# A change to a kernel

A Trainium2 kernel in raw Bass. Each change is traced through the code before it is run; then its result is given, and at the end why.

## The inputs

The reference program's inputs, by name, type and shape:

~~~text
x: float32 [128, 64, 128]
ctx_1024: float32 [128, 64, 128]
L0_xattn_Wk_w: float32 [128, 128]
L0_xattn_Wk_b: float32 [128]
L0_xattn_Wq_w: float32 [128, 128]
L0_xattn_Wq_b: float32 [128]
L0_xattn_Wv_w: float32 [128, 128]
L0_xattn_Wv_b: float32 [128]
L0_xattn_Wo_w: float32 [128, 128]
L0_xattn_Wo_b: float32 [128]
L0_ffn_qweights: int32 [6, 128, 128]
L0_ffn_scales: float32 [6, 128, 8]
L0_ffn_biases: float32 [6, 128]
L0_ffn_lora_a: float32 [6, 32, 128]
L0_ffn_lora_b: float32 [6, 128, 32]
L0_ffn_ln_gamma: float32 [3, 128]
L0_ffn_ln_beta: float32 [3, 128]
~~~

## The kernel

This version passes the check below. Parts that the changes do not touch are left out, as marked.

~~~python
from contextlib import ExitStack
import concourse.bass as bass
from concourse import mybir
F32 = mybir.dt.float32
F16 = mybir.dt.float16
BF16 = mybir.dt.bfloat16
I32 = mybir.dt.int32
ALU = mybir.AluOpType
ACT = mybir.ActivationFunctionType
AX_X = mybir.AxisListType.X
BATCH, SEQ, D = 128, 64, 128
HEADS = 16
DH = D // HEADS
TOKENS = BATCH * SEQ
P = 128
TILE = P
CHUNK = 512
TPC = CHUNK // TILE
NCHUNK = TOKENS // CHUNK
PPC = CHUNK // (2 * SEQ)
GROUPS = 4
SLOTS = HEADS // GROUPS
ROWS_PER_SLOT = DH * 2 * 2
GROUP = 16
NSC = D // GROUP
RANK = 32
NLIN = 6
NBLK = 3
EPS = 1e-5
SCALE = 1.0 / (DH ** 0.5)
STACK_DMAS = SLOTS + 2
ROW_BQ, ROW_BK, ROW_BV, ROW_BO = 0, 1, 2, 3
ROW_BL = 4
ROW_GAMMA = ROW_BL + NLIN
ROW_BETA = ROW_GAMMA + NBLK
NROWS = ROW_BETA + NBLK
BIAS_ROWS = [ROW_BV, ROW_BO, ROW_BL, ROW_BL + 2, ROW_BL + 4]
STAGES = 8
EARLY = {13: (0,), 14: (1, 2), 16: (3, 4)}
FIRST_STEP = 5
def build(nc, x, ctx_in, wk, bk, wq, bq, wv, bv, wo, bo, qw, qs, qb, la, lb, gamma, beta, out):
# ... lines 42 to 45 left out
    q_dram = nc.dram_tensor("q_parts", [NCHUNK, P, 2, 2 * CHUNK], F16, kind="Internal").ap()
    k_dram = nc.dram_tensor("k_parts", [NCHUNK, P, 2, CHUNK], F16, kind="Internal").ap()
    with ExitStack() as es:
        def sb(name, shape, dt=F32):
            return es.enter_context(nc.sbuf_tensor(name, shape, dt))
        def ps(name, shape, dt=F32):
            return es.enter_context(nc.psum_tensor(name, shape, dt))
        def sem(name):
            return es.enter_context(nc.semaphore(name))
        ident = sb("ident", [P, P])
# ... lines 56 to 63 left out
        la_in = [sb("la_in0", [P, P]), sb("la_in1", [2 * RANK, P])]
# ... lines 65 to 77 left out
        w_deq = sb("w_deq", [P, NLIN, P])
        w_eff = sb("w_eff", [P, NLIN, P])
        lb_t = [sb("lb_t0", [P, P]), sb("lb_t1", [2 * RANK, P])]
        lin_t = sb("lin_t", [P, NLIN, P])
        x_all = sb("x_all", [P, NCHUNK, TPC, D])
# ... lines 83 to 87 left out
        rstd = sb("rstd", [P, TPC])
        nmr = sb("nmr", [P, TPC])
        xln = sb("xln", [P, TPC, D])
# ... lines 91 to 115 left out
        bank = [score_ps[0][:, 0:CHUNK], score_ps[0][:, CHUNK:], score_ps[1][:, 0:CHUNK], score_ps[1][:, CHUNK:],
                att_ps[:, :], wo_ps[:, :], work0[:, :], work1[:, :]]
# ... lines 118 to 124 left out
        s_split = sem("s_split")
        s_tr = sem("s_tr")
        s_wready = sem("s_wready")
        s_pick = sem("s_pick")
        s_deq = sem("s_deq")
        s_lbt_ps = sem("s_lbt_ps")
        s_lbt = sem("s_lbt")
        s_lora = sem("s_lora")
        s_weff = sem("s_weff")
        s_lint_ps = sem("s_lint_ps")
        s_lint = sem("s_lint")
# ... lines 136 to 142 left out
        s_nmr = sem("s_nmr")
        s_xln = sem("s_xln")
        s_xln_ps = sem("s_xln_ps")
# ... lines 146 to 178 left out
        def live(c):
            return not isinstance(c, int) or 0 <= c < NCHUNK
        def some(count):
            return not isinstance(count, int) or count > 0
        def query0(pair, b):
            return 256 * (pair // 2) + SEQ * (pair % 2) + TILE * b
        def chunks(eng, body, step):
            for c in range(-3, 2):
                body(c, c % 2, c // 2)
            with eng.Fori(1, 6) as i:
                body(2 * i, 0, i)
                body(2 * i + 1, 1, i)
            for c in range(12, NCHUNK + 2):
                body(c, c % 2, c // 2)
                for t in EARLY.get(c, ()):
                    step(t, t % 2)
        def steps(eng, body):
            for t in range(FIRST_STEP, 8):
                body(t, t % 2)
            with eng.Fori(4, 8) as i:
                body(2 * i, 0)
                body(2 * i + 1, 1)
            for t in range(16, NCHUNK + STAGES - 1):
                body(t, t % 2)
        def first_layer_bank(v, t):
            return bank[6] if isinstance(t, int) and t == 2 else bank[3 - v]
        def transpose_bank(v, t):
            return bank[3] if isinstance(t, int) and t < FIRST_STEP else (None, bank[5], bank[4], bank[3])[v]
        def second_layer_bank(v, t):
            return bank[6] if isinstance(t, int) and t < FIRST_STEP else (None, bank[4], bank[3], bank[6])[v]
        block = es.enter_context(nc.Block())
        @block.sync
        def _(sp):
            sp.dma_start(x_all[:, 0, :, :], x_t[0]).then_inc(s_xin[0], 16)
            for k, src in (("q", wq), ("k", wk)):
                sp.dma_start(w_in[k][:, :], src).then_inc(s_qk_load, 16)
            sp.dma_start(ctx_sb[0][:, :, :], ctx_t[0]).then_inc(s_ctxin[0], 16)
            for r, src in ((ROW_BQ, bq), (ROW_BK, bk), (ROW_BV, bv), (ROW_BO, bo)):
                sp.dma_start(rows[r:r + 1, :], src.rearrange("(a n) -> a n", a=1)).then_inc(s_row_load, 16)
            sp.dma_start(rows[ROW_BL:ROW_BL + NLIN, :], qb).then_inc(s_row_load, 16)
            sp.dma_start(rows[ROW_GAMMA:ROW_GAMMA + NBLK, :], gamma).then_inc(s_row_load, 16)
            sp.dma_start(rows[ROW_BETA:ROW_BETA + NBLK, :], beta).then_inc(s_row_load, 16)
            sp.dma_start(x_all[:, 1, :, :], x_t[1]).then_inc(s_xin[1], 16)
            for k, src in (("v", wv), ("o", wo)):
                sp.dma_start(w_in[k][:, :], src).then_inc(s_vo_load, 16)
            def chunk(c, par, half):
                if isinstance(c, int) and c == -2:
                    sp.dma_start(x_all[:, 2:4, :, :], x_pt[:, 2:4, :, :]).then_inc(s_xin[2], 16)
                    sp.dma_start(qw_in[:, :, :], qw.rearrange("l o d -> o l d")).then_inc(s_fload, 16)
                    sp.dma_start(qs_in[:, :, :], qs.rearrange("l o s -> o l s")).then_inc(s_fload, 16)
                    la_rows = la.rearrange("l r d -> (l r) d")
                    sp.dma_start(la_in[0][:, :], la_rows[0:P, :]).then_inc(s_fload, 16)
                    sp.dma_start(la_in[1][:, :], la_rows[P:, :]).then_inc(s_fload, 16)
                    sp.dma_start(lb_in[:, :, :], lb.rearrange("l o r -> o l r")).then_inc(s_fload, 16)
                if live(c + 2):
                    sp.wait_ge(s_q_lo, c + 3)
                    sp.dma_start(q_dram[c + 2], parts[par][:, 0, :, :].rearrange("f l t -> f (l t)").unsqueeze(1)
                                 .broadcast_to([P, 2, 2 * CHUNK])).then_inc(s_q_out, 16)
                if live(c + 4):
                    if live(c + 2):
                        sp.wait_ge(s_ctx_ps, c + 3)
                    sp.dma_start(ctx_sb[par][:, :, :], ctx_t[c + 4]).then_inc(s_ctxin[par], 16)
                    if not isinstance(c, int) or c >= 0:
                        sp.dma_start(x_all[:, c + 4, :, :], x_t[c + 4]).then_inc(s_xnext[par], 16)
                if live(c + 2):
                    if live(c):
                        sp.wait_ge(s_scores, PPC * (c + 1))
                    sp.wait_ge(s_k_lo, c + 3)
                    sp.dma_start(k_dram[c + 2], parts[par][:, 1, :, :]).then_inc(s_k_out, 16)
                    if isinstance(c, int) and c < 0:
                        sp.wait_ge(s_const, c + 8)
                    sp.wait_ge(s_q_out, 16 * (c + 3))
                    src = q_dram[c + 2].rearrange("(g s j) a (l t) -> s (j a l) g t", g=GROUPS, s=SLOTS, l=2)
                    for s in range(SLOTS):
                        r = ROWS_PER_SLOT * s
                        sp.dma_start(q_stack[par][r:r + ROWS_PER_SLOT, :, s, :], src[s]).then_inc(s_stack[par], 16)
                    sp.wait_ge(s_k_out, 16 * (c + 3))
                    src = k_dram[c + 2].rearrange("(g r) l t -> (r l) g t", g=GROUPS)
                    for a in range(2):
                        sp.dma_start(k_stack[par][a:P:2, :, :], src).then_inc(s_stack[par], 16)
            def step(t, par):
                k = t - 7
                if live(k):
                    sp.wait_ge(p_out, k + 1)
                    sp.dma_start(out_t[k], x_all[:, k, :, :]).then_inc(s_store, 16)
            chunks(sp, chunk, step)
            steps(sp, step)
            sp.wait_ge(s_store, 16 * NCHUNK)
        @block.gpsimd
        def _(pool):
            nc.gpsimd.memset(ident[:, :], 0.0).then_inc(s_const, 1)
            pool.wait_ge(s_const, 1)
            nc.gpsimd.affine_select(out=ident[:, :], in_=ident[:, :], compare_op=ALU.not_equal, fill=1.0, base=0,
# ... lines 272 to 274 left out
            def chunk(c, par, half):
                if isinstance(c, int) and c == -2:
                    nc.gpsimd.memset(bias3[:, :], 0.0).then_inc(s_const, 1)
                    nc.gpsimd.memset(wo_split[:, :, :, :], 0.0).then_inc(s_const, 1)
                    nc.gpsimd.memset(q_stack[0][:, :, :, :].bitcast(F32), 0.0).then_inc(s_const, 1)
                if isinstance(c, int) and c == -1:
                    nc.gpsimd.memset(q_stack[1][:, :, :, :].bitcast(F32), 0.0).then_inc(s_const, 1)
                    for i in range(2):
                        nc.gpsimd.memset(v_diag[i][:, :], 0.0).then_inc(s_const, 1)
                for p in range(PPC):
                    n = PPC * c + p
                    mc = c - (p == 0)
                    if live(mc):
                        m = n - 1
                        pool.wait_ge(s_rz, m + 1)
                        e = probs[(p - 1) % 4]
                        nc.gpsimd.tensor_tensor(e[:, :, :], e[:, :, :],
                                                rz[(p - 1) % 4][:, :].unsqueeze(1).broadcast_to([P, HEADS, SEQ]),
                                                ALU.mult).then_inc(s_probs, 1)
                    if p == 1 and live(c + 3):
                        pool.wait_ge(s_stats, c + 4)
                        if some(c + 3):
                            pool.wait_ge(s_xln, c + 3)
                        nc.gpsimd.tensor_tensor(rstd[:, :], veps[:, :], minus_half[:, 0:TPC], ALU.pow).then_inc(s_rstd, 1)
                        pool.wait_ge(s_rstd, c + 4)
                        nc.gpsimd.tensor_tensor(nmr[:, :], negmean[:, :], rstd[:, :], ALU.mult).then_inc(s_nmr, 1)
            def norm_scales(b, lo, hi, count):
                pool.wait_ge(p_st[b], count)
                nc.gpsimd.tensor_tensor(rs2[b][:, lo:hi], ve2[b][:, lo:hi], minus_half[:, lo:hi],
                                        ALU.pow).then_inc(p_rs[b], 1)
                pool.wait_ge(p_rs[b], count)
                nc.gpsimd.tensor_tensor(nmr2[b][:, lo:hi], nm2[b][:, lo:hi], rs2[b][:, lo:hi],
                                        ALU.mult).then_inc(p_nmr[b], 1)
            def step(t, par):
# ... lines 309 to 318 left out
                if live(t):
# ... lines 320 to 326 left out
                    nc.gpsimd.tensor_tensor(z[0][par][:, :, :], z[0][par][:, :, :],
                                            nmr2[0][:, 0:TPC].unsqueeze(2).broadcast_to([P, TPC, D]),
                                            ALU.add).then_inc(p_z[0], 1)
            chunks(pool, chunk, step)
            steps(pool, step)
        @block.vector
        def _(dve):
            dve.wait_ge(s_const, 2)
            nc.vector.tensor_copy(ident_bf[:, :], ident[:, :]).then_inc(s_cast, 1)
            nc.vector.tensor_scalar(neg_ident[:, :], ident[:, :], -1.0, None, ALU.mult).then_inc(s_cast, 1)
            def small_weights():
                nc.vector.tensor_tensor(pick_a[:, :], ident[:, 0:NROWS], ident[:, 32:32 + NROWS], ALU.add).then_inc(s_pick, 1)
                dve.wait_ge(s_pick, 1)
                nc.vector.tensor_tensor(pick[:, :], pick_a[:, :], ident[:, 64:64 + NROWS], ALU.add).then_inc(s_pick, 1)
                dve.wait_ge(s_pick, 2)
                for i, r in enumerate(BIAS_ROWS):
                    nc.vector.tensor_copy(pick_row[:, i, :], pick[:, r:r + 1].broadcast_to([P, P])).then_inc(s_pick, 1)
                dve.wait_ge(s_row_load, 16 * 7)
                nc.vector.tensor_copy(rows_h[:, :].rearrange("p (h j) -> p h j", j=DH),
                                      rows[:, :].rearrange("p (j h) -> p h j", j=DH)).then_inc(s_wperm, 1)
                dve.wait_ge(s_const, 5)
                nc.vector.tensor_copy(bias3[0:NROWS, :], rows[:, :]).then_inc(s_split, 1)
                dve.wait_ge(s_split, 1)
                nc.vector.tensor_tensor(row_r1[:, :], rows[:, :], bias3[0:NROWS, :], ALU.subtract).then_inc(s_split, 1)
                dve.wait_ge(s_split, 2)
                nc.vector.tensor_copy(bias3[32:32 + NROWS, :], row_r1[:, :]).then_inc(s_split, 1)
                nc.vector.tensor_copy(row_mid[:, :], row_r1[:, :]).then_inc(s_split, 1)
                dve.wait_ge(s_split, 4)
                nc.vector.tensor_tensor(row_r2[:, :], row_r1[:, :], row_mid[:, :],
                                        ALU.subtract).then_inc(s_split, 1)
                dve.wait_ge(s_split, 5)
                nc.vector.tensor_copy(bias3[64:64 + NROWS, :], row_r2[:, :]).then_inc(s_split, 1)
                dve.wait_ge(s_vo_load, 16 * 2)
                wo_cols = w_in["o"][:, :].rearrange("p (j o u) -> p o u j", o=2, u=8)
                for o in range(2):
                    for b in range(2):
                        dst = wo_split[:, o, b, :].rearrange("p (u b j) -> p b u j", u=8, b=2)
                        nc.vector.tensor_copy(dst[:, b], wo_cols[:, o]).then_inc(s_wperm, 1)
            def feed_forward_weights():
                dve.wait_ge(s_fload, 16 * 5)
                nc.vector.tensor_scalar(w_deq[:, :, :], qw_in[:, :, :], 1.0 / 7.5, -1.0, ALU.mult,
                                        ALU.add).then_inc(s_deq, 1)
                dve.wait_ge(s_deq, 1)
                nc.vector.tensor_tensor(
                    w_deq[:, :, :].rearrange("p l (s e) -> p (l s) e", e=GROUP),
                    w_deq[:, :, :].rearrange("p l (s e) -> p (l s) e", e=GROUP),
                    qs_in[:, :, :].rearrange("p l s -> p (l s)").unsqueeze(2).broadcast_to([P, NLIN * NSC, GROUP]),
                    ALU.mult).then_inc(s_deq, 1)
                dve.wait_ge(s_lbt_ps, 2)
                nc.vector.tensor_copy(lb_t[0][:, :], bank[4][:, 0:P]).then_inc(s_lbt, 1)
                nc.vector.tensor_copy(lb_t[1][:, :], bank[5][0:2 * RANK, 0:P]).then_inc(s_lbt, 1)
                dve.wait_ge(s_deq, 2)
                for i in range(NLIN):
                    dve.wait_ge(s_lora, i + 1)
                    nc.vector.tensor_tensor(w_eff[:, i, :], bank[i % 4][:, 0:P] if i < 4 else bank[i][:, 0:P],
                                            w_deq[:, i, :], ALU.add).then_inc(s_weff, 1)
            def combine(k, bn_done, step_done, used, done, st, ag, ve, nm):
                dve.wait_ge(bn_done, k + 1)
                nc.vector.tensor_tensor(ag[:, 0, :], st[:, :, 1], st[:, :, 4], ALU.add)
                nc.vector.scalar_tensor_tensor(ag[:, 1, :], st[:, :, 2], EPS * D, st[:, :, 5], ALU.add, ALU.add)
                nc.vector.tensor_tensor(ag[:, 2, :], st[:, :, 1], st[:, :, 4], ALU.subtract).then_inc(step_done, 1)
                dve.wait_ge(step_done, 2 * k + 1)
                nc.vector.scalar_tensor_tensor(ag[:, 3, :], ag[:, 2, :], 0.25, ag[:, 2, :], ALU.mult,
                                               ALU.mult).then_inc(step_done, 1)
                dve.wait_ge(step_done, 2 * k + 2)
                if some(k):
                    dve.wait_ge(used, k)
                nc.vector.tensor_scalar(nm[:, :], ag[:, 0, :], -0.5, None, ALU.mult)
                nc.vector.scalar_tensor_tensor(ve[:, :], ag[:, 1, :], 1.0 / D, ag[:, 3, :], ALU.mult,
                                               ALU.add).then_inc(done, 1)
            def chunk(c, par, half):
                if isinstance(c, int) and c == -2:
                    small_weights()
                for p in range(PPC):
                    n = PPC * c + p
                    if isinstance(c, int) and c == -1 and p == 3:
                        feed_forward_weights()
                    if live(c):
                        dve.wait_ge(s_scores, n + 1)
                        if some(n - 1):
                            dve.wait_ge(s_shifted, n - 1)
                        nc.vector.tensor_reduce(negmax[p % 2][:, :],
                                                score_ps[p % 2][:, :].rearrange("p (h k) -> p k h", k=SEQ),
                                                AX_X, ALU.max, negate=True).then_inc(s_negmax, 1)
                    if p == 1 and live(c + 3):
                        if isinstance(c, int) and c + 3 < 3:
                            dve.wait_ge(s_xin[c + 3], 16)
                        elif not isinstance(c, int) or c + 3 >= 4:
                            dve.wait_ge(s_xnext[1 - par], 16 * (half + par))
                        for t in range(TPC):
                            ins = nc.vector.bn_stats(stats[:, t, :], x_all[:, c + 3, t, :])
                        ins.then_inc(s_bn, 1)
                        combine(c + 3, s_bn, s_aggr, s_nmr, s_stats, stats, agg, veps, negmean)
                    mc = c - (p == 0)
                    if live(mc):
                        m = n - 1
                        q = (p - 1) % 2
                        dve.wait_ge(s_exp, m + 1)
                        nc.vector.tensor_reduce(zsum[q][:, :], probs[(p - 1) % 4][:, :, :].rearrange("p h k -> p k h"),
                                                AX_X, ALU.add).then_inc(s_zsum, 1)
                        dve.wait_ge(s_zsum, m + 1)
                        if some(m - 3):
                            dve.wait_ge(s_probs, m - 3)
                        nc.vector.reciprocal(rz[(p - 1) % 4][:, :], zsum[q][:, :]).then_inc(s_rz, 1)
                    if p == 3 and live(c - 2):
                        dve.wait_ge(s_wo, c - 1)
                        nc.vector.tensor_tensor(x_all[:, c - 2, :, :],
                                                wo_ps[:, :].rearrange("p (t d) -> p t d", t=TPC),
                                                x_all[:, c - 2, :, :], ALU.add).then_inc(s_x2, 1)
            def batch_stats(b, lo, hi, count):
                combine(count - 1, p_bn[b], p_mv[b], p_nmr[b], p_st[b], st2[b][:, lo:hi, :], ag2[b][:, :, lo:hi],
                        ve2[b][:, lo:hi], nm2[b][:, lo:hi])
            def step(t, par):
                if isinstance(t, int) and t <= FIRST_STEP:
                    dve.wait_ge(s_x2, t + 1 if t < FIRST_STEP else NCHUNK)
                if live(t):
                    for i in range(TPC):
# ... lines 444 to 459 left out
                if live(t - 4) or live(t - 2):
                    ins.then_inc(p_bn[1], 1)
                    batch_stats(1, 0 if live(t - 4) else TPC, 2 * TPC if live(t - 2) else TPC, t - 1)
                for v, k in ((3, t - 7), (2, t - 5), (1, t - 3)):
                    if live(k):
                        q = (par - 2 * v - 1) % 2
                        dve.wait_ge(p_c[v], k + 1)
                        if v == 3:
                            if some(k):
                                dve.wait_ge(p_ht, k)
                        elif some(k - 1):
                            dve.wait_ge(p_h[v + 1], k - 1)
                        nc.vector.scalar_tensor_tensor(h[v][0 if v == 3 else q][:, :], second_layer_bank(v, t),
                                                       cols[:, ROW_BL + 2 * v - 1:ROW_BL + 2 * v],
                                                       h[v - 1][q][:, :], ALU.add, ALU.add).then_inc(p_h[v], 1)
                if live(t - 7):
                    k = t - 7
                    dve.wait_ge(p_ht, k + 1)
                    nc.vector.tensor_tensor(x_all[:, k, :, :], bank[5].rearrange("p (t d) -> p t d", t=TPC),
                                            x_all[:, k, :, :], ALU.add).then_inc(p_out, 1)
            chunks(dve, chunk, step)
            steps(dve, step)
        @block.scalar
        def _(act):
            def transposed(i):
                act.wait_ge(s_tr, (1, 2, 4)[i])
                nc.scalar.activation(w_t["qkv"[i]][:, :].rearrange("p (h j) -> p h j", j=DH),
                                     bank[i][:, 0:P].rearrange("p (j h) -> p h j", j=DH), ACT.Copy).then_inc(s_wready, 1)
            transposed(0)
            transposed(1)
            def feed_forward_weights():
                for i in range(NLIN):
                    act.wait_ge(s_lint_ps, i + 1)
                    nc.scalar.activation(lin_t[:, i, :], bank[i][:, 0:P] if i < 4 else bank[i % 4][:, P:2 * P],
                                         ACT.Copy).then_inc(s_lint, 1)
            def chunk(c, par, half):
                if isinstance(c, int) and c == -2:
                    act.wait_ge(s_tr, 3)
                    nc.scalar.activation(cols[:, :], bank[3][:, 0:NROWS], ACT.Copy).then_inc(s_wready, 1)
                    nc.scalar.activation(cols_h[:, :], bank[3][:, NROWS:2 * NROWS], ACT.Copy).then_inc(s_wready, 1)
                if isinstance(c, int) and c == -1:
                    transposed(2)
                    act.wait_ge(s_tr, 5)
                    nc.scalar.activation(wo_t[:, :, :, :].rearrange("p o b n -> p (o b n)"), bank[4],
                                         ACT.Copy).then_inc(s_wready, 1)
                def exponentials(p):
                    n = PPC * c + p
                    act.wait_ge(s_shifted, n + 1)
                    if some(n - 3):
                        act.wait_ge(s_pv, n - 3)
                    nc.scalar.activation(probs[p][:, :, :].rearrange("p h k -> p (h k)"), score_ps[p % 2][:, :],
                                         ACT.Exp, scale=SCALE).then_inc(s_exp, 1)
                if live(c):
                    exponentials(0)
                if live(c + 2):
                    act.wait_ge(s_ctx_ps, c + 3)
                    if some(c + 1):
                        act.wait_ge(s_v_ps, c + 1)
                    nc.scalar.activation(ctx_tr[par][:, :], work1[:, :], ACT.Copy).then_inc(s_ctx_t, 1)
                    act.wait_ge(s_xln_ps, c + 3)
                    if some(c + 2):
                        act.wait_ge(s_q_ps, c + 2)
                    nc.scalar.activation(xln_t[:, :], work0[:, :], ACT.Copy).then_inc(s_xln_t, 1)
                if live(c):
                    exponentials(1)
                if live(c + 2):
                    act.wait_ge(s_q_ps, c + 3)
                    if some(c + 1):
                        act.wait_ge(s_q_out, 16 * (c + 1))
                    if isinstance(c, int) and c == -2:
                        act.wait_ge(s_wready, 4)
                    nc.scalar.activation(parts[par][:, 0, 0, :], work0[:, :], ACT.Identity,
                                         bias=cols_h[:, ROW_BQ:ROW_BQ + 1]).then_inc(s_q_hi, 1)
                    act.wait_ge(s_q_rest, c + 3)
                    nc.scalar.activation(parts[par][:, 0, 1, :], work0[:, :], ACT.Identity,
                                         bias=cols_h[:, ROW_BQ:ROW_BQ + 1]).then_inc(s_q_lo, 1)
                if live(c - 1):
                    act.wait_ge(s_pv, PPC * c)
                    if some(c - 2):
                        act.wait_ge(s_wo, c - 2)
                    nc.scalar.activation(att_t[1 - par][:, :, :].rearrange("p o t -> p (o t)"), att_ps[:, :],
                                         ACT.Copy).then_inc(s_att_t, 1)
                if live(c):
                    exponentials(2)
                if live(c + 2):
                    act.wait_ge(s_k_ps, c + 3)
                    if some(c + 1):
                        act.wait_ge(s_k_out, 16 * (c + 1))
                    nc.scalar.activation(parts[par][:, 1, 0, :], work1[:, :], ACT.Identity,
                                         bias=cols_h[:, ROW_BK:ROW_BK + 1]).then_inc(s_k_hi, 1)
                    act.wait_ge(s_k_rest, c + 3)
                    nc.scalar.activation(parts[par][:, 1, 1, :], work1[:, :], ACT.Identity,
                                         bias=cols_h[:, ROW_BK:ROW_BK + 1]).then_inc(s_k_lo, 1)
                if isinstance(c, int) and c == -1:
                    feed_forward_weights()
                if live(c):
                    exponentials(3)
                if live(c + 1):
                    act.wait_ge(s_v_ps, c + 2)
                    if live(c - 1):
                        act.wait_ge(s_pv, PPC * c)
                    elif isinstance(c, int) and c == -1:
                        act.wait_ge(s_const, 9)
                    for b in range(2):
                        dst = v_diag[1 - par][SEQ * b:SEQ * (b + 1), :].rearrange("p (u a e) -> p u a e", a=4, e=16)
                        ins = nc.scalar.activation(
                            dst[:, :, 0:4:3, DH * b:DH * (b + 1)],
                            work0[SEQ * b:SEQ * (b + 1), :].rearrange("p (u s j) -> p u s j", s=2, j=DH), ACT.Copy)
                    ins.then_inc(s_v, 1)
                if live(c + 3):
                    act.wait_ge(s_nmr, c + 4)
                    if some(c + 3):
                        act.wait_ge(s_xln_ps, c + 3)
                    for t in range(TPC):
                        ins = nc.scalar.activation(xln[:, t, :], x_all[:, c + 3, t, :], ACT.Identity,
                                                   bias=nmr[:, t:t + 1], scale=rstd[:, t:t + 1])
                    ins.then_inc(s_xln, 1)
            def normalise(v, k, b, lo, count, src):
                act.wait_ge(p_nmr[b], count)
                if some(k):
                    act.wait_ge(p_zt[v], k)
                for t in range(TPC):
                    ins = nc.scalar.activation(z[v][0][:, t, :], src[:, TILE * t:TILE * (t + 1)], ACT.Identity,
                                               bias=nmr2[b][:, lo + t:lo + t + 1], scale=rs2[b][:, lo + t:lo + t + 1])
                ins.then_inc(p_z[v], 1)
            def step(t, par):
                for v, k in ((3, t - 7), (2, t - 5), (1, t - 3)):
                    if live(k):
                        act.wait_ge(p_zt[v], k + 1)
                        if some(k):
                            act.wait_ge(p_c[v], k)
                        nc.scalar.activation(g[v - 1][:, :], transpose_bank(v, t), ACT.Gelu,
                                             bias=cols[:, ROW_BETA + v - 1:ROW_BETA + v],
                                             scale=cols[:, ROW_GAMMA + v - 1:ROW_GAMMA + v]).then_inc(p_g[v], 1)
                if live(t - 6):
                    normalise(3, t - 6, 0, TPC, t + 1, bank[0])
                if live(t - 4):
                    normalise(2, t - 4, 1, 0, t - 1, bank[1])
                if live(t - 2):
                    normalise(1, t - 2, 1, TPC, t - 1, first_layer_bank(1, t))
                if live(t - 1):
                    k = t - 1
                    act.wait_ge(p_zt[0], k + 1)
                    if some(k - 1):
                        act.wait_ge(p_h[1], k - 1)
                    nc.scalar.activation(h[0][(par - 1) % 2][:, :], bank[7], ACT.Copy).then_inc(p_h[0], 1)
            chunks(act, chunk, step)
            steps(act, step)
        @block.tensor
        def _(pe):
            pe.wait_ge(s_const, 2)
            pe.wait_ge(s_qk_load, 16 * 2)
            for i, k in enumerate("qk"):
                nc.tensor.transpose(bank[i][:, 0:P], w_in[k][:, :], ident[:, :]).then_inc(s_tr, 1)
            pe.wait_ge(s_wperm, 1)
            nc.tensor.transpose(bank[3][:, 0:NROWS], rows[:, :], ident[0:NROWS, 0:NROWS])
            nc.tensor.transpose(bank[3][:, NROWS:2 * NROWS], rows_h[:, :],
                                ident[0:NROWS, 0:NROWS]).then_inc(s_tr, 1)
            pe.wait_ge(s_wready, 2)
            pe.wait_ge(s_cast, 2)
            def value_and_output_weights():
                pe.wait_ge(s_vo_load, 16 * 2)
                nc.tensor.transpose(bank[2][:, 0:P], w_in["v"][:, :], ident[:, :]).then_inc(s_tr, 1)
                pe.wait_ge(s_wperm, 5)
                for o in range(2):
                    for b in range(2):
                        ins = nc.tensor.transpose(bank[4][:, P * (2 * o + b):P * (2 * o + b + 1)],
                                                  wo_split[:, o, b, :], ident[:, :])
                ins.then_inc(s_tr, 1)
            def feed_forward_weights():
                pe.wait_ge(s_fload, 16 * 5)
                pe.wait_ge(s_wready, 6)
                pe.wait_ge(s_pick, 2 + len(BIAS_ROWS))
                pe.wait_ge(s_split, 6)
                lb_cols = lb_in[:, :, :].rearrange("p l r -> p (l r)")
                nc.tensor.transpose(bank[4][:, 0:P], lb_cols[:, 0:P], ident[:, :]).then_inc(s_lbt_ps, 1)
                nc.tensor.transpose(bank[5][0:2 * RANK, 0:P], lb_cols[:, P:], ident[:, :]).then_inc(s_lbt_ps, 1)
                pe.wait_ge(s_lbt, 2)
                for i in range(NLIN):
                    r = RANK * (i % 4)
                    nc.tensor.matmul(bank[i][:, 0:P], lb_t[i // 4][r:r + RANK, :], la_in[i // 4][r:r + RANK, :],
                                     start=True, stop=True).then_inc(s_lora, 1)
                for i in range(NLIN):
                    pe.wait_ge(s_weff, i + 1 if i < 4 else NLIN)
                    if i >= 4:
                        pe.wait_ge(s_lint, i - 3)
                    nc.tensor.transpose(bank[i][:, 0:P] if i < 4 else bank[i % 4][:, P:2 * P], w_eff[:, i, :],
                                        ident[:, :]).then_inc(s_lint_ps, 1)
            def bias_rows(dst, which, head_major=False):
                src = bias3[:, :].rearrange("p (j h) -> p h j", j=DH) if head_major else bias3[:, :]
                src = src.unsqueeze(1).broadcast_to([P, TPC] + list(src.shape[1:]))
                nc.tensor.matmul(dst, pick_row[:, which, :], src, start=True, stop=False, skip_group_check=True)
            def project_out(t, att):
                b, u = t % 2, t // 2
                for o in range(2):
                    ins = nc.tensor.matmul(wo_ps[:, TILE * t:TILE * (t + 1)], att[:, o, TILE * u:TILE * (u + 1)],
                                           wo_t[:, o, b, :], start=False, stop=o == 1, skip_group_check=True)
                return ins
            def chunk(c, par, half):
                if isinstance(c, int) and c == -1:
                    value_and_output_weights()
                for p in range(PPC):
                    n = PPC * c + p
                    if isinstance(c, int) and c == -1 and p == 3:
                        feed_forward_weights()
                    mc, mp = (c, p + 1) if p < 3 else (c + 1, 0)
                    if live(mc):
                        m = n + 1
                        mpar = mp % 2
                        mb = par if p < 3 else 1 - par
                        if mp == 0:
                            mh = half if par == 0 else half + 1
                            pe.wait_ge(s_stack[mb], 16 * STACK_DMAS * (mh + 1))
                            if isinstance(c, int) and c == -1:
                                pe.wait_ge(s_lint, NLIN)
                        if some(m - 1):
                            pe.wait_ge(s_exp, m - 1)
                        for grp in range(GROUPS):
                            for b in range(2):
                                q0, k0 = query0(mp, b), TILE * mp + SEQ * b
                                ins = nc.tensor.matmul(
                                    score_ps[mpar][SEQ * b:SEQ * (b + 1), 256 * grp:256 * (grp + 1)],
                                    k_stack[mb][:, grp, k0:k0 + SEQ], q_stack[mb][:, grp, :, q0:q0 + SEQ],
                                    start=grp % 2 == 0, stop=False, skip_group_check=True)
                        ins.then_inc(s_scores, 1)
                    if live(c):
                        pe.wait_ge(s_negmax, n + 1)
                        for o in range(2):
                            ins = nc.tensor.matmul(score_ps[p % 2][:, CHUNK * o:CHUNK * (o + 1)], ident_bf[:, :],
                                                   negmax[p % 2][:, :].unsqueeze(1).broadcast_to([P, 8, SEQ]),
                                                   start=False, stop=True, skip_group_check=True)
                        ins.then_inc(s_shifted, 1)
                    if p == 0 and live(c + 2):
                        pe.wait_ge(s_ctxin[par], 16 * (half + 2))
                        if some(c + 2):
                            pe.wait_ge(s_k_lo, c + 2)
                        dst = work1[:, :].rearrange("p (u v b k) -> p u b v k", u=2, v=2, b=2)
# ... lines 697 to 707 left out
                    if p == 3 and live(c + 1):
# ... lines 709 to 717 left out
                        ins.then_inc(s_v_ps, 1)
                    mc, mp = (c, p - 2) if p >= 2 else (c - 1, p + 2)
                    if live(mc):
                        m = n - 2
                        mb = par if p >= 2 else 1 - par
                        pe.wait_ge(s_probs, m + 1)
                        if mp == 0:
                            pe.wait_ge(s_v, mc + 1)
                            if some(mc):
                                pe.wait_ge(s_att_t, mc)
                        for o in range(2):
                            for s in range(2):
                                for grp in range(4):
                                    hd = 8 * o + 2 * grp + s
                                    v0 = 32 * (HEADS * mp + hd)
                                    c0 = 256 * o + SEQ * mp
                                    ins = nc.tensor.matmul(
                                        att_ps[32 * grp:32 * (grp + 1), c0:c0 + SEQ], v_diag[mb][:, v0:v0 + 32],
                                        probs[mp][:, hd, :], start=(mp == 0 and o == 0 and s == 0),
                                        stop=False, skip_group_check=True, tile_position=(0, 32 * grp))
                        ins.then_inc(s_pv, 1)
                    if p == 0 and live(c + 2):
                        pe.wait_ge(s_xln, c + 3)
                        if some(c + 1):
                            pe.wait_ge(s_v, c + 1)
                        for t in range(TPC):
                            ins = nc.tensor.transpose(work0[:, TILE * t:TILE * (t + 1)], xln[:, t, :], ident[:, :])
                        ins.then_inc(s_xln_ps, 1)
                    if p == 1 and live(c + 2):
                        pe.wait_ge(s_q_hi, c + 3)
                        nc.tensor.matmul(work0[:, :], neg_ident[:, :], parts[par][:, 0, 0, :], start=False, stop=True,
                                         skip_group_check=True).then_inc(s_q_rest, 1)
                    if p == 2 and live(c + 2):
                        pe.wait_ge(s_k_hi, c + 3)
                        nc.tensor.matmul(work1[:, :], neg_ident[:, :], parts[par][:, 1, 0, :], start=False, stop=True,
                                         skip_group_check=True).then_inc(s_k_rest, 1)
                    if p == 3 and live(c - 1):
                        pe.wait_ge(s_att_t, c)
                        if some(c - 1):
                            pe.wait_ge(s_x2, c - 1)
                        bias_rows(wo_ps[:, :], 1)
                        project_out(0, att_t[1 - par])
                    if p < 3 and live(c - 2):
                        ins = project_out(p + 1, att_t[par])
                        if p == 2:
                            ins.then_inc(s_wo, 1)
            def transpose_z(v, k, dst, i=0):
                pe.wait_ge(p_z[v], k + 1)
                for t in range(TPC):
                    ins = nc.tensor.transpose(dst[:, TILE * t:TILE * (t + 1)], z[v][i][:, t, :], ident[:, :])
                ins.then_inc(p_zt[v], 1)
            def first_layer(v, hk, dst):
                bias_rows(dst, 1 + v)
                for t in range(TPC):
                    ins = nc.tensor.matmul(dst[:, TILE * t:TILE * (t + 1)], hk[:, TILE * t:TILE * (t + 1)],
                                           lin_t[:, 2 * v - 2, :], start=False, stop=True, skip_group_check=True)
                ins.then_inc(p_y[v], 1)
            def step(t, par):
                if isinstance(t, int):
                    if t == 1:
                        pe.wait_ge(s_k_lo, NCHUNK)
# ... lines 779 to 823 left out
_INS = ["x", "ctx_1024", "L0_xattn_Wk_w", "L0_xattn_Wk_b", "L0_xattn_Wq_w", "L0_xattn_Wq_b", "L0_xattn_Wv_w",
        "L0_xattn_Wv_b", "L0_xattn_Wo_w", "L0_xattn_Wo_b", "L0_ffn_qweights", "L0_ffn_scales", "L0_ffn_biases",
        "L0_ffn_lora_a", "L0_ffn_lora_b", "L0_ffn_ln_gamma", "L0_ffn_ln_beta"]
def kernel(**inputs):
# ... lines 828 to 833 left out
    for name in _INS:
        a = _np.ascontiguousarray(inputs[name])
        arrays[f"in_{name}"] = a
        args.append(nc.dram_tensor(f"in_{name}", a.shape, _mybir.dt.from_np(a.dtype), kind="ExternalInput").ap())
    args.append(nc.dram_tensor("out_0", (BATCH, SEQ, D), F32, kind="ExternalOutput").ap())
# ... lines 839 to 842 left out
~~~

## The check

Each version is built for the chip and then run in the instruction-level simulator with its race detector on. The run must end, and the outputs must be finite and agree with the reference within bounds. A version can fail by a data race, a semaphore race, a deadlock, NaN or inf, wrong values, a read of memory that it has not written, or a refusal by the build. The simulator fills memory that was never written with NaN and refuses most reads of bytes that still belong to an earlier tile. The race detector takes semaphore waits and drains, with what follows from them, as order. Queue order serves between TensorE's matmuls and transposes, except in the row-tile case below; on another engine it does not order a compute instruction's write after an earlier compute instruction's read, whatever the distance. It also counts as data races, when nothing orders them, two engines on one PSUM bank and 32-partition quadrant, reads included; two matmuls from different row tiles of one tiling mode into one bank and quadrant; and two Pool instructions in which different Q7 cores both read or both write the same 16 partitions, the cores being counted from each operand's start partition. A wait on an engine's compute instruction covers its earlier compute instructions. Most reads of SBUF or PSUM bytes last written under another tensor's name are refused, padding included.

## Change 1, to the kernel above

~~~diff
--- before.py
+++ after.py
@@ -200,6 +200,10 @@
                 body(2 * i + 1, 1)
             for t in range(16, NCHUNK + STAGES - 1):
                 body(t, t % 2)
+        def product_bank(i):
+            return bank[i % 4][:, P * (i // 4):P * (i // 4 + 1)]
+        def layer_bank(i):
+            return bank[(4, 5, 0)[i // 2]][:, P * (i % 2):P * (i % 2 + 1)]
         def first_layer_bank(v, t):
             return bank[6] if isinstance(t, int) and t == 2 else bank[3 - v]
         def transpose_bank(v, t):
@@ -373,13 +377,13 @@
                     qs_in[:, :, :].rearrange("p l s -> p (l s)").unsqueeze(2).broadcast_to([P, NLIN * NSC, GROUP]),
                     ALU.mult).then_inc(s_deq, 1)
                 dve.wait_ge(s_lbt_ps, 2)
-                nc.vector.tensor_copy(lb_t[0][:, :], bank[4][:, 0:P]).then_inc(s_lbt, 1)
-                nc.vector.tensor_copy(lb_t[1][:, :], bank[5][0:2 * RANK, 0:P]).then_inc(s_lbt, 1)
+                nc.vector.tensor_copy(lb_t[0][:, :], bank[0][:, 0:P]).then_inc(s_lbt, 1)
+                nc.vector.tensor_copy(lb_t[1][:, :], bank[1][0:2 * RANK, 0:P]).then_inc(s_lbt, 1)
                 dve.wait_ge(s_deq, 2)
+                dve.wait_ge(s_lora, NLIN)
                 for i in range(NLIN):
-                    dve.wait_ge(s_lora, i + 1)
-                    nc.vector.tensor_tensor(w_eff[:, i, :], bank[i % 4][:, 0:P] if i < 4 else bank[i][:, 0:P],
-                                            w_deq[:, i, :], ALU.add).then_inc(s_weff, 1)
+                    nc.vector.tensor_tensor(w_eff[:, i, :], product_bank(i), w_deq[:, i, :],
+                                            ALU.add).then_inc(s_weff, 1)
             def combine(k, bn_done, step_done, used, done, st, ag, ve, nm):
                 dve.wait_ge(bn_done, k + 1)
                 nc.vector.tensor_tensor(ag[:, 0, :], st[:, :, 1], st[:, :, 4], ALU.add)
@@ -397,10 +401,10 @@
             def chunk(c, par, half):
                 if isinstance(c, int) and c == -2:
                     small_weights()
+                if isinstance(c, int) and c == -1:
+                    feed_forward_weights()
                 for p in range(PPC):
                     n = PPC * c + p
-                    if isinstance(c, int) and c == -1 and p == 3:
-                        feed_forward_weights()
                     if live(c):
                         dve.wait_ge(s_scores, n + 1)
                         if some(n - 1):
@@ -487,11 +491,12 @@
                                      bank[i][:, 0:P].rearrange("p (j h) -> p h j", j=DH), ACT.Copy).then_inc(s_wready, 1)
             transposed(0)
             transposed(1)
-            def feed_forward_weights():
-                for i in range(NLIN):
-                    act.wait_ge(s_lint_ps, i + 1)
-                    nc.scalar.activation(lin_t[:, i, :], bank[i][:, 0:P] if i < 4 else bank[i % 4][:, P:2 * P],
-                                         ACT.Copy).then_inc(s_lint, 1)
+            def transposed_layers():
+                for u in range(NLIN // 2):
+                    act.wait_ge(s_lint_ps, u + 1)
+                    for i in (2 * u, 2 * u + 1):
+                        ins = nc.scalar.activation(lin_t[:, i, :], layer_bank(i), ACT.Copy)
+                    ins.then_inc(s_lint, 2)
             def chunk(c, par, half):
                 if isinstance(c, int) and c == -2:
                     act.wait_ge(s_tr, 3)
@@ -551,9 +556,17 @@
                     nc.scalar.activation(parts[par][:, 1, 1, :], work1[:, :], ACT.Identity,
                                          bias=cols_h[:, ROW_BK:ROW_BK + 1]).then_inc(s_k_lo, 1)
                 if isinstance(c, int) and c == -1:
-                    feed_forward_weights()
+                    transposed_layers()
                 if live(c):
                     exponentials(3)
+                if live(c + 3):
+                    act.wait_ge(s_nmr, c + 4)
+                    if some(c + 3):
+                        act.wait_ge(s_xln_ps, c + 3)
+                    for t in range(TPC):
+                        ins = nc.scalar.activation(xln[:, t, :], x_all[:, c + 3, t, :], ACT.Identity,
+                                                   bias=nmr[:, t:t + 1], scale=rstd[:, t:t + 1])
+                    ins.then_inc(s_xln, 1)
                 if live(c + 1):
                     act.wait_ge(s_v_ps, c + 2)
                     if live(c - 1):
@@ -566,14 +579,6 @@
                             dst[:, :, 0:4:3, DH * b:DH * (b + 1)],
                             work0[SEQ * b:SEQ * (b + 1), :].rearrange("p (u s j) -> p u s j", s=2, j=DH), ACT.Copy)
                     ins.then_inc(s_v, 1)
-                if live(c + 3):
-                    act.wait_ge(s_nmr, c + 4)
-                    if some(c + 3):
-                        act.wait_ge(s_xln_ps, c + 3)
-                    for t in range(TPC):
-                        ins = nc.scalar.activation(xln[:, t, :], x_all[:, c + 3, t, :], ACT.Identity,
-                                                   bias=nmr[:, t:t + 1], scale=rstd[:, t:t + 1])
-                    ins.then_inc(s_xln, 1)
             def normalise(v, k, b, lo, count, src):
                 act.wait_ge(p_nmr[b], count)
                 if some(k):
@@ -626,25 +631,23 @@
                         ins = nc.tensor.transpose(bank[4][:, P * (2 * o + b):P * (2 * o + b + 1)],
                                                   wo_split[:, o, b, :], ident[:, :])
                 ins.then_inc(s_tr, 1)
-            def feed_forward_weights():
+            def low_rank_columns():
                 pe.wait_ge(s_fload, 16 * 5)
-                pe.wait_ge(s_wready, 6)
-                pe.wait_ge(s_pick, 2 + len(BIAS_ROWS))
-                pe.wait_ge(s_split, 6)
                 lb_cols = lb_in[:, :, :].rearrange("p l r -> p (l r)")
-                nc.tensor.transpose(bank[4][:, 0:P], lb_cols[:, 0:P], ident[:, :]).then_inc(s_lbt_ps, 1)
-                nc.tensor.transpose(bank[5][0:2 * RANK, 0:P], lb_cols[:, P:], ident[:, :]).then_inc(s_lbt_ps, 1)
+                nc.tensor.transpose(bank[0][:, 0:P], lb_cols[:, 0:P], ident[:, :]).then_inc(s_lbt_ps, 1)
+                nc.tensor.transpose(bank[1][0:2 * RANK, 0:P], lb_cols[:, P:], ident[:, :]).then_inc(s_lbt_ps, 1)
+            def low_rank_products():
                 pe.wait_ge(s_lbt, 2)
+                pe.wait_ge(s_wready, 5)
                 for i in range(NLIN):
                     r = RANK * (i % 4)
-                    nc.tensor.matmul(bank[i][:, 0:P], lb_t[i // 4][r:r + RANK, :], la_in[i // 4][r:r + RANK, :],
+                    nc.tensor.matmul(product_bank(i), lb_t[i // 4][r:r + RANK, :], la_in[i // 4][r:r + RANK, :],
                                      start=True, stop=True).then_inc(s_lora, 1)
-                for i in range(NLIN):
-                    pe.wait_ge(s_weff, i + 1 if i < 4 else NLIN)
-                    if i >= 4:
-                        pe.wait_ge(s_lint, i - 3)
-                    nc.tensor.transpose(bank[i][:, 0:P] if i < 4 else bank[i % 4][:, P:2 * P], w_eff[:, i, :],
-                                        ident[:, :]).then_inc(s_lint_ps, 1)
+            def transpose_layers(u):
+                pe.wait_ge(s_weff, 2 * u + 2)
+                for i in (2 * u, 2 * u + 1):
+                    ins = nc.tensor.transpose(layer_bank(i), w_eff[:, i, :], ident[:, :])
+                ins.then_inc(s_lint_ps, 1)
             def bias_rows(dst, which, head_major=False):
                 src = bias3[:, :].rearrange("p (j h) -> p h j", j=DH) if head_major else bias3[:, :]
                 src = src.unsqueeze(1).broadcast_to([P, TPC] + list(src.shape[1:]))
@@ -658,10 +661,16 @@
             def chunk(c, par, half):
                 if isinstance(c, int) and c == -1:
                     value_and_output_weights()
+                    low_rank_columns()
                 for p in range(PPC):
                     n = PPC * c + p
-                    if isinstance(c, int) and c == -1 and p == 3:
-                        feed_forward_weights()
+                    if isinstance(c, int) and c == -1:
+                        if p == 1:
+                            low_rank_products()
+                        elif p == 3:
+                            transpose_layers(2)
+                            pe.wait_ge(s_pick, 2 + len(BIAS_ROWS))
+                            pe.wait_ge(s_split, 6)
                     mc, mp = (c, p + 1) if p < 3 else (c + 1, 0)
                     if live(mc):
                         m = n + 1
@@ -743,6 +752,9 @@
                         for t in range(TPC):
                             ins = nc.tensor.transpose(work0[:, TILE * t:TILE * (t + 1)], xln[:, t, :], ident[:, :])
                         ins.then_inc(s_xln_ps, 1)
+                    if isinstance(c, int) and c == -1 and p in (1, 2):
+                        pe.wait_ge(s_wready, 6)
+                        transpose_layers(p - 1)
                     if p == 1 and live(c + 2):
                         pe.wait_ge(s_q_hi, c + 3)
                         nc.tensor.matmul(work0[:, :], neg_ident[:, :], parts[par][:, 0, 0, :], start=False, stop=True,
~~~

### Trace

1. The hunks, in order.
- H1: `product_bank(i)` gives banks 0-3 columns 0:128 for i=0..3, banks 0 and 1 columns 128:256 for i=4,5. `layer_bank(i)` gives banks 4,4,5,5,0,0, columns 0:128 and 128:256 in turn.
- H2: DVE copies `lb_t` from banks 0 and 1, waits `s_lora` >= 6 once, and reads `product_bank(i)`.
- H3: DVE `feed_forward_weights()` moves to the start of c=-1.
- H4: ACT `transposed_layers` waits `s_lint_ps` >= u+1, makes two copies, and adds 2 to `s_lint`.
- H5, H6: the call is renamed; the `xln` block moves ahead of the `v_diag` block.
- H7: PE gains `low_rank_columns` (banks 0, 1), `low_rank_products` (waits `s_lbt` 2, `s_wready` 5) and `transpose_layers(u)`.
- H8: columns at the start of c=-1, products at p=1, `transpose_layers(2)` and the `s_pick`/`s_split` waits at p=3.
- H9: the end of p=1 and p=2 waits `s_wready` 6 and runs u=0, u=1.

2. PE order at c=-1: value/output transposes, columns, p=0 work, products (start of p=1), u=0 (end of p=1), u=1 (end of p=2), u=2 (start of p=3), `s_lint` >= 6, first scores. Parts of PE `chunk` (lines 697-707, 709-717) are left out.

3. Are banks 0 and 1 free for `low_rank_columns`? ACT `transposed(0)` and `transposed(1)` read them and bring `s_wready` to 2. PE has `pe.wait_ge(s_wready, 2)` in its prologue, which orders the overwrite.

4. DVE copies against the column transposes. `dve.wait_ge(s_lbt_ps, 2)` covers both transposes. ACT in the same window reads banks 2 and 4 only (`transposed(2)`, `wo_t`), and bank 3 at c=-2. None of these is bank 0 or 1.

5. Products into banks 0-3. `s_lbt` >= 2 covers the DVE reads of banks 0 and 1. The `s_wready` count runs: q 1, k 2, `cols` 3, `cols_h` 4, v 5, `wo_t` 6. So `s_wready` >= 5 covers the reads of bank 3 and bank 2.

6. Do two products from different row tiles meet in one bank? `r = RANK * (i % 4)` gives:
- i=0: r=0, bank 0. i=4: r=0, bank 0, columns 128:256.
- i=1: r=32, bank 1. i=5: r=32, bank 1.
- i=2: r=64, bank 2. i=3: r=96, bank 3.
Each shared bank has a single row tile, so queue order serves. The operands for i=4,5 are `lb_t[1][0:32]`, `lb_t[1][32:64]`, inside the 64 partitions. The `start=True` of i=4 clears bits over bank 0; the Trainium skill, PSUM — Partial Sum Buffer, states that such a matmul clears the written-bits and leaves the data. Product 0 survives, and nothing accumulates onto it.

7. DVE adds. `dve.wait_ge(s_lora, NLIN)` follows all six products, and `s_deq` >= 2 covers `w_deq`. `s_weff` then counts 1..6. The reads go to banks 0,1,2,3,0,1, with PE done writing those banks. The mapping `w_eff[i] = product_i + w_deq[i]` is kept.

8. u=0 into bank 4 (`att_ps`). It waits `s_wready` >= 6, the `wo_t` copy out of bank 4, and `s_weff` >= 2. The transposes write bank 4 while DVE may still read banks 2,3,0,1; no bank is shared. ACT reads bank 4 after `s_lint_ps` >= 1, which increments on the last of the two transposes, and PE writes bank 4 next in the attention matmuls, after `s_lint` >= 6.

9. u=1 into bank 5 (`wo_ps`), after `s_weff` >= 4. No printed line touches bank 5 earlier in this version. The later `bias_rows(wo_ps)` at c=1 comes behind `pe.wait_ge(s_lint, NLIN)`.

10. u=2 into bank 0, columns 0:256. It waits `s_weff` >= 6, so all DVE reads of bank 0 have completed. The products that wrote bank 0 came from the 32-row tile; they are ordered through `s_lora` 6, then DVE, then `s_weff`. The column transpose before product 0 is ordered through `s_lbt_ps` and `s_lbt`. ACT reads after `s_lint_ps` >= 3. The first scores write banks 0 and 1 after `s_lint` >= 6; bank 1's last DVE read is covered by `s_weff` 6. Scores in banks 2 and 3 come later still on PE.

11. Semaphore counts. `s_lint_ps` takes three increments against waits 1, 2, 3. `s_lint` takes 2, 4, 6 against the single remaining wait of 6, which only the last increment meets. The increment of 2 on an activation: the Trainium skill, Trainium Kernel Development and Optimization, lists compute semaphores as incrementing by 1, and this is the one unusual operand in the change. No printed line shows a refusal of another value, so it stays a residual risk at build.

12. Can the early DVE block deadlock? DVE at c=-1 waits `s_fload`, `s_lbt_ps` 2 and `s_lora` 6 before its p=1 statistics for chunk 2.
- `s_fload`: SP issues those DMAs at the start of c=-2 with no wait before them.
- PE to reach the columns needs `s_wperm` 5 from `small_weights` at c=-2, and its own c=-2 work.
- PE p=0 at c=-1 needs `s_ctxin[1]`, `s_k_lo` 1 and `s_xln` >= 2. The last comes from ACT at c=-2, which needs `s_nmr` 2, from Pool at c=-2, from `s_stats` 2, from DVE at c=-2. All are earlier than the block.
- Products need `s_wready` 5, the first act of ACT at c=-1, after `s_tr` 4.
None depends on DVE at c=-1 past its `s_lbt` copies.

13. Can ACT and PE lock around `transposed_layers`? ACT at c=-1 passes `s_q_ps` 2, `s_q_rest` 2, `s_k_ps` 2 and `s_k_rest` 2 before it. PE's u=0 and u=1 wait only on `s_wready` 6 (early in ACT c=-1) and `s_weff` (DVE, needing only `s_lora`). `s_q_rest` and `s_k_rest` follow directly at p=1 and p=2. u=2 opens p=3, and PE then waits `s_lint` 6, which ACT reaches next. `s_v_ps` 1 comes after that wait, and ACT asks for it after the call. The chain is acyclic.

14. The moved `xln` block, any c. It waits `s_nmr` >= c+4 and `s_xln_ps` >= c+3.
- `s_xln_ps` c+3 comes from PE at p=0 of chunk c, and ACT has already waited for that value earlier in the chunk.
- `s_nmr` c+4 comes from Pool at p=1 of chunk c, after `s_rz` up to 4c+1 (`exponentials(0)`, earlier) and `s_stats` c+4 from DVE at p=1. That needs `s_scores` 4c+2, issued at PE p=0.
- For c=-3 the values are `s_nmr` 1 with no second wait; for c=5, 9 and 8; for c=12, 16 and 15.
None needs `s_v` of this chunk. The block keeps its own waits, and the `v_diag` block keeps `s_v_ps` and `s_pv`. Does any wait on `s_xln` stand in for the `v_diag` read of `work0`? PE at c+1, p=0 has its own `pe.wait_ge(s_v, c + 1)`, which at that chunk equals c+2, the count the copy of chunk c produces. At PE c=0 it is 1, from ACT c=-1. That closes the reuse of `work0`.

15. Removed waits. `s_pick` and `s_split` still stand at the start of p=3, ahead of the value projection at p=3 and of every printed `bias_rows` call. `s_lint` >= i-3 guarded banks 0 and 1 in the old layout, which is gone. `s_wready` 6 now precedes the first new write of bank 4.

16. Weighing. No race, cycle or value change follows from the printed lines. The riskiest new access is `transpose_layers(2)` into bank 0 over the products, closed by `pe.wait_ge(s_weff, 2 * u + 2)` at 6. The increment of 2 and the unseen PE lines remain as small risks. The forecast is a pass.

Verdict before the run: it passes the check (chance of passing: 85 in 100).

### Result

The version passed the check.

## Why change 1 passed

A near version failed with a data race:

~~~text
PsumBankConflict: PSUM bank conflict (core 0): DVE READ(score_ps0) and the earlier PE WRITE(score_ps0) both use PSUM bank 0, partitions 0-31, and nothing orders them: the earlier instruction is PE instruction #36 and engine DVE is only synchronized with PE instructions through #32.
Prior Instruction I-2795 :  PE Matmult out=[dt.float32@score_ps0_set+128:[[1024, 128], [1, 128]]] in=[dt.float32@la_in1_set:[[128, 32], [1, 128]], dt.float32@lb_t1_set:[[128, 32], [1, 128]]] start_tensor_calc=True stop_tensor_calc=True tile_size=(32, 128) tile_position=(0, 0)  update:S[s_lora]++1
[cut]
~~~

From that version to this one (the hunks that bear on the fault; 2 others are left out):

~~~diff
--- before.py
+++ after.py
@@ -201,7 +201,8 @@
             for t in range(16, NCHUNK + STAGES - 1):
                 body(t, t % 2)
-        def layer_bank(i, use):
-            q = P * (2 * use + i // 4)
-            return bank[i % 4][:, q:q + P]
+        def product_bank(i):
+            return bank[i % 4][:, P * (i // 4):P * (i // 4 + 1)]
+        def layer_bank(i):
+            return bank[(4, 5, 0)[i // 2]][:, P * (i % 2):P * (i % 2 + 1)]
         def first_layer_bank(v, t):
             return bank[6] if isinstance(t, int) and t == 2 else bank[3 - v]
@@ -380,7 +381,7 @@
                 nc.vector.tensor_copy(lb_t[1][:, :], bank[1][0:2 * RANK, 0:P]).then_inc(s_lbt, 1)
                 dve.wait_ge(s_deq, 2)
+                dve.wait_ge(s_lora, NLIN)
                 for i in range(NLIN):
-                    dve.wait_ge(s_lora, i + 1)
-                    nc.vector.tensor_tensor(w_eff[:, i, :], layer_bank(i, 0), w_deq[:, i, :],
+                    nc.vector.tensor_tensor(w_eff[:, i, :], product_bank(i), w_deq[:, i, :],
                                             ALU.add).then_inc(s_weff, 1)
             def combine(k, bn_done, step_done, used, done, st, ag, ve, nm):
@@ -639,9 +642,11 @@
                 for i in range(NLIN):
                     r = RANK * (i % 4)
-                    nc.tensor.matmul(layer_bank(i, 0), lb_t[i // 4][r:r + RANK, :], la_in[i // 4][r:r + RANK, :],
+                    nc.tensor.matmul(product_bank(i), lb_t[i // 4][r:r + RANK, :], la_in[i // 4][r:r + RANK, :],
                                      start=True, stop=True).then_inc(s_lora, 1)
-            def transpose_layer(i):
-                pe.wait_ge(s_weff, i + 1)
-                nc.tensor.transpose(layer_bank(i, 1), w_eff[:, i, :], ident[:, :]).then_inc(s_lint_ps, 1)
+            def transpose_layers(u):
+                pe.wait_ge(s_weff, 2 * u + 2)
+                for i in (2 * u, 2 * u + 1):
+                    ins = nc.tensor.transpose(layer_bank(i), w_eff[:, i, :], ident[:, :])
+                ins.then_inc(s_lint_ps, 1)
             def bias_rows(dst, which, head_major=False):
                 src = bias3[:, :].rearrange("p (j h) -> p h j", j=DH) if head_major else bias3[:, :]
@@ -664,7 +669,5 @@
                             low_rank_products()
                         elif p == 3:
-                            for i in range(4, NLIN):
-                                transpose_layer(i)
-                            pe.wait_ge(s_wready, 6)
+                            transpose_layers(2)
                             pe.wait_ge(s_pick, 2 + len(BIAS_ROWS))
                             pe.wait_ge(s_split, 6)
@@ -751,6 +754,6 @@
                         ins.then_inc(s_xln_ps, 1)
                     if isinstance(c, int) and c == -1 and p in (1, 2):
-                        transpose_layer(2 * p - 2)
-                        transpose_layer(2 * p - 1)
+                        pe.wait_ge(s_wready, 6)
+                        transpose_layers(p - 1)
                     if p == 1 and live(c + 2):
                         pe.wait_ge(s_q_hi, c + 3)
~~~

The most fragile place is the new packing of two products per bank. `product_bank(i)` puts products 4 and 5 into banks 0 and 1, columns 128:256, beside products 0 and 1. The line that keeps it right is the single `dve.wait_ge(s_lora, NLIN)` ahead of the adds: all six matmuls have completed before DVE reads any of them.

The near version kept `dve.wait_ge(s_lora, i + 1)`, so the add for i=0 needed only `s_lora` 1. Its message names I-2795, with `lb_t1_set`, `la_in1_set`, output offset 128 and tile position (0, 0), which is product 4. DVE was synchronized through PE instruction #32 and the write is #36, four matmuls later, so the reader is likely the add for i=0.

The rule comes from the message and from the Trainium skill, PSUM — Partial Sum Buffer: two engines on one bank and 32-partition quadrant collide even at different columns. The two agree.

The per-product wait also stands in the original passing kernel. There the six products had six separate banks, and the adds for i=4,5 read `bank[i]`.

The near version also put the transposes of layers 0 and 1 into banks 0 and 1 behind waits of only `s_weff` 1 and 2, so the adds for i=4,5 could still be outstanding there, likely a second conflict (not in the printed part of the message). The passing version uses banks 4 and 5, and bank 0 only after `s_weff` reaches 6. The chip was not run.

The trace in hindsight. Step 7 decided it: `dve.wait_ge(s_lora, NLIN)` follows all six products, so the reads of banks 0,1,2,3,0,1 meet no PE write. Step 6 supplied the shared banks. Step 16 named `transpose_layers(2)` as the riskiest access; the near run points to the add against product 4 instead.

Step 4 is too narrow where it says that ACT reads banks 2 and 4 only: at c=-1 ACT also copies out of `work1` and `work0`, banks 7 and 6. Neither is bank 0 or 1, so its conclusion stands.

Steps 9, 12, 13 and 15 rested partly on left-out PE lines: other uses of bank 5, the sources of `s_q_ps` and `s_k_ps`, and the value projection. The pass settles those for the simulator. It also shows that the build accepts `then_inc(s_lint, 2)`, the doubt of step 11; that increment on the chip is not run.

To carry over. When a change packs several matmul outputs into different columns of one PSUM bank, check that the first read by another engine waits for the last matmul into that bank, not only for the one whose columns it reads, or that the later matmuls into the bank wait for that read. A per-item wait that held with one bank per item no longer covers it.
